# A change to a kernel

A Trainium2 kernel in raw Bass. Each change is traced through the code before it is run; then its result is given, and at the end why.

## The inputs

From the reference program:

~~~python
kernel_name = 'mk_audio_tower_d1_tok_audfeat256_r4_84e5c6'
~~~

The reference program's inputs, by name, type and shape:

~~~text
x: float32 [32, 256, 64]
L0_tok_w: float32 [64]
L0_tok_b: float32 [1]
L0_attn_Wq: float32 [64, 64]
L0_attn_bq: float32 [64]
L0_attn_Wk: float32 [64, 64]
L0_attn_bk: float32 [64]
L0_attn_Wv: float32 [64, 64]
L0_attn_bv: float32 [64]
L0_attn_Wo: float32 [64, 64]
L0_attn_bo: float32 [64]
L0_ffn_gamma: float32 [64]
L0_ffn_beta: float32 [64]
L0_ffn_Wr: float32 [64, 8]
L0_ffn_br: float32 [8]
L0_ffn_W1: float32 [8, 64, 128]
L0_ffn_b1: float32 [8, 128]
L0_ffn_W2: float32 [8, 128, 64]
L0_ffn_b2: float32 [8, 64]
~~~

## The kernel

This version passes the check below. Parts that the changes do not touch are left out, as marked.

~~~python
import concourse.bass as bass
from concourse import mybir
from concourse.alu_op_type import AluOpType as ALU
from contextlib import ExitStack
def audio_tower_kernel(
    nc: bass.Bass,
    x: bass.AP,
    tok_w: bass.AP,
    tok_b: bass.AP,
    Wq: bass.AP,
    bq: bass.AP,
    Wk: bass.AP,
    bk: bass.AP,
    Wv: bass.AP,
    bv: bass.AP,
    Wo: bass.AP,
    bo: bass.AP,
    gamma: bass.AP,
    beta: bass.AP,
    Wr: bass.AP,
    br: bass.AP,
    W1: bass.AP,
# ... lines 23 to 26 left out
):
# ... lines 28 to 31 left out
    ACT = mybir.ActivationFunctionType
    AX = mybir.AxisListType
    B, N, D = x.shape
    S = out.shape[1]
    P = 128
    T = N // P
    R = 2
    Q = S // R
    NE, HID = W1.shape[0], W1.shape[2]
    PAIRS = B // 2
    UNITS = PAIRS // 2
    TT = 2 * T
    G = 2 * R
    TU = 2 * G
    C = 2 * S
    VX = D + 2
    SCALE = float(D) ** -0.5
    EPS = 1e-5
    x_tiles = x.rearrange("b (t p) d -> p (b t) d", p=P)
    h_sorted = nc.dram_tensor("h_sorted", (B * N, D), fp32).ap()
# ... lines 52 to 54 left out
    with ctx:
        def sb(name, shape, dt=fp32):
            return ctx.enter_context(nc.sbuf_tensor(name, shape, dt))
        def sem(name):
            return ctx.enter_context(nc.semaphore(name))
        ident = sb("ident", [P, P])
        later = sb("later", [P, T * P])
        ones_bf = sb("ones_bf", [P, 1], bf16)
# ... lines 63 to 72 left out
        bqk_col = sb("bqk_col", [P, 1])
        bv_col = sb("bv_col", [D, 1])
        wqk_hi = sb("wqk_hi", [P, 2 * D], fp32r)
        wqk_lo = sb("wqk_lo", [P, 2 * D], fp32r)
        wvx_hi = sb("wvx_hi", [P, VX], fp32r)
        wvx_lo = sb("wvx_lo", [P, VX], fp32r)
# ... lines 79 to 98 left out
        X = sb("X", [P, B * T, D])
# ... lines 100 to 102 left out
        score = [sb(f"score{i}", [P, TT]) for i in range(2)]
        expneg = sb("expneg", [P, TT])
# ... lines 105 to 107 left out
        greater = sb("greater", [P, 2, (T + 1) * P], bf16)
# ... lines 109 to 120 left out
        zT = [sb(f"zT{i}", [P, C], fp32r) for i in range(2)]
        qk = [sb(f"qk{i}", [P, C]) for i in range(2)]
        k0 = [sb(f"k0_{i}", [P, C]) for i in range(2)]
# ... lines 124 to 126 left out
        E = [sb(f"E{i}", [Q, G, S]) for i in range(2)]
        den = [sb(f"den{i}", [Q, G]) for i in range(2)]
        ET = [sb(f"ET{i}", [Q, R * S]) for i in range(2)]
        OT = sb("OT", [P, S])
# ... lines 131 to 168 left out
        acc = [sb(f"acc{i}", [P, C]) for i in range(2)]
        y = sb("y", [Q, PAIRS, G, D])
        PS = [ctx.enter_context(nc.psum_tensor(f"PS{i}", [P, 512], fp32)) for i in range(8)]
        srow = PS[0]
        zT_ps = PS[1][:, 0:C]
        qk_ps = PS[2][:, 0:C]
        v_ps, csum_ps = PS[3][0:Q, 0:G * VX], PS[3][:, G * VX:G * VX + TT]
        S_ps = [PS[4], PS[5]]
        ET_ps = [PS[6], PS[7]]
        OT_ps = PS[6][:, 0:S]
        back_ps = PS[7][0:Q, 0:R * P]
# ... lines 180 to 182 left out
        aux_ps = PS[7]
        x_in = [sem(f"x_in{i}") for i in range(4)]
        cst_in, attn_in, ffn_in, w1_in = sem("cst_in"), sem("attn_in"), sem("ffn_in"), sem("w1_in")
        N_CST, N_ATTN, N_FFN, N_W1 = 3, 12, 9, 2
        pool_prep, pool_cst, pe_prep, act_prep, dve_prep = (
            sem("pool_prep"), sem("pool_cst"), sem("pe_prep"), sem("act_prep"), sem("dve_prep"))
        PRE = 6
        pre = sem("pre")
        expneg_ok, srow_ok, csum_ok = sem("expneg_ok"), sem("srow_ok"), sem("csum_ok")
        CMP, RANK = TT, 2
        cmp_ok, ranked = sem("cmp_ok"), sem("ranked")
        scattered = [sem(f"scattered{i}") for i in range(2)]
        h0_in = [sem(f"h0_in{i}") for i in range(2)]
        NRM = 4
        nrm = sem("nrm")
        hb_ok, sq_ok, rstd_ok, z_ok, zhi_ok, zlo_ok = (
            sem("hb_ok"), sem("sq_ok"), sem("rstd_ok"), sem("z_ok"), sem("zhi_ok"), sem("zlo_ok"))
        zTp_ok, zT_ok = sem("zTp_ok"), sem("zT_ok")
        qkv_ok, qk_ok, k0_ok, v_ok = sem("qkv_ok"), sem("qk_ok"), sem("k0_ok"), sem("v_ok")
        S_ok, max_ok, exp_ok = sem("S_ok"), sem("max_ok"), sem("exp_ok")
        MAX, SCL, FIN = 3, 3, 2
        scaled = sem("scaled")
        ETp_ok, ET_ok, OTp_ok, OT_ok, back_ok = (
            sem("ETp_ok"), sem("ET_ok"), sem("OTp_ok"), sem("OT_ok"), sem("back_ok"))
        h1_ok = sem("h1_ok")
        LN = 5
        ln, usq_ok, urstd_ok, uhi_ok, ulo_ok = (
            sem("ln"), sem("usq_ok"), sem("urstd_ok"), sem("uhi_ok"), sem("ulo_ok"))
        uTp_ok, uT_ok = sem("uTp_ok"), sem("uT_ok")
        lgp_ok = sem("lgp_ok")
        TOP = 23
        top, tanh_ok = sem("top"), sem("tanh_ok")
        mTp_ok, mT_ok = sem("mTp_ok"), sem("mT_ok")
        mbp_ok, mb_ok = sem("mbp_ok"), sem("mb_ok")
        hidp_ok, hid_ok, yp_ok, ye_ok, acc_ok = (
            sem("hidp_ok"), sem("hid_ok"), sem("yp_ok"), sem("ye_ok"), sem("acc_ok"))
        backB_ok, y_ok = sem("backB_ok"), sem("y_ok")
        stored = sem("stored")
        block = ctx.enter_context(nc.Block())
        def item(half, j, lag, count):
            m = half + (j - lag) // 2
            n = 2 * half + (j - lag)
            if isinstance(half, int) and not 0 <= n < count:
                return None
            return n, m, (j - lag) % 2
        A_LAG, B_LAG = 8, 3
        def run_a(eng, step):
            for s in range(A_LAG):
                step(s // 2, s % 2)
            with eng.Fori(A_LAG // 2, PAIRS // 2) as half:
                step(half, 0)
                step(half, 1)
            for s in range(PAIRS, PAIRS + A_LAG):
                step(s // 2, s % 2)
        def run_b(eng, step):
            for s in range(B_LAG + 1):
                step(s // 2, s % 2)
            with eng.Fori((B_LAG + 1) // 2, UNITS // 2) as half:
                step(half, 0)
                step(half, 1)
            for s in range(UNITS, UNITS + B_LAG):
                step(s // 2, s % 2)
        def first(n, k=1):
            return isinstance(n, int) and n < k
        @block.sync
        def _(sp):
# ... lines 249 to 260 left out
            sp.dma_start(wo_nat[:, :], Wo).then_inc(attn_in, 16)
            sp.dma_start(bqk_col[0:D, :], bq.unsqueeze(1)).then_inc(attn_in, 16)
            sp.dma_start(bqk_col[D:P, :], bk.unsqueeze(1)).then_inc(attn_in, 16)
            sp.dma_start(bv_col[:, :], bv.unsqueeze(1)).then_inc(attn_in, 16)
            sp.dma_start(vbias[:, D:D + 1], bq[0:1].partition_broadcast(Q)).then_inc(attn_in, 16)
            sp.dma_start(vbias[:, D + 1:VX], bk[0:1].partition_broadcast(Q)).then_inc(attn_in, 16)
            a, b = TT * cuts[3], TT * cuts[4]
            sp.dma_start(X[:, a:b, :], x_tiles[:, a:b, :]).then_inc(x_in[3], 16)
# ... lines 269 to 278 left out
            def step_a(half, j):
                it = item(half, j, 2, PAIRS)
                if it:
                    n, m, i = it
                    sp.wait_ge(scattered[i], 16 * TT * (m + 1))
                    sp.dma_start(H0[i][:, :, :].rearrange("p (b r) d -> p b (r d)", b=2),
                                 h_rows[:, bass.ds(2 * n, 2), :]).then_inc(h0_in[i], 16)
            run_a(sp, step_a)
            def step_b(half, j):
                it = item(half, j, 3, UNITS)
                if it:
                    n, m, i = it
                    sp.wait_ge(y_ok, n + 1)
                    sp.dma_start(out_rows[:, bass.ds(4 * n, 4), :],
                                 y[:, bass.ds(2 * n, 2), :, :].rearrange("p c (b r) d -> p (c b) (r d)", r=R))\
                        .then_inc(stored, 16)
# ... lines 295 to 297 left out
        def _(pool):
            pool.memset(ident[:, :], 0.0).then_inc(pool_prep, 1)
            pool.memset(later[:, :], 1.0).then_inc(pool_prep, 1)
            pool.memset(ones_bf[:, :], 1.0).then_inc(pool_prep, 1)
            pool.memset(neg_half[:, :], -0.5).then_inc(pool_prep, 1)
            pool.wait_ge(pool_prep, 4)
# ... lines 304 to 307 left out
            pool.iota(row_index[:, :], pattern=[[N, B], [P, T]], base=0, channel_multiplier=1,
                      allow_small_or_imprecise_dtypes=True).then_inc(pool_prep, 1)
            pool.iota(falling[:, :], pattern=[[-1, NE]], base=NE, channel_multiplier=0,
                      allow_small_or_imprecise_dtypes=True).then_inc(pool_prep, 1)
            for i in range(2):
                pool.memset(k0[i][:, :], 0.0).then_inc(pool_prep, 1)
                pool.memset(mT[i][:, :].bitcast(fp32), 0.0).then_inc(pool_prep, 1)
            pool.memset(pick[:, :, :, :], 0.0).then_inc(pool_prep, 1)
# ... lines 316 to 322 left out
            def step_a(half, j):
                send = item(half, j, 1, PAIRS)
                it = item(half, j, 3, PAIRS)
                if it:
                    n, m, i = it
                    pool.wait_ge(h0_in[i], 16 * (m + 1))
                    pool.wait_ge(pool_prep, POOL_PREP)
                    pool.tensor_tensor(H1[:, bass.ds(n, 1), :].rearrange("p a (g d) -> p (a g) d", d=D),
                                       H0[i][:, :, :], bo_bc[0:Q, None, :].to_broadcast([Q, G, D]), ALU.add)\
                        .then_inc(hb_ok, 1)
                it = item(half, j, 4, PAIRS)
                if it:
                    n, m, i = it
                    pool.wait_ge(zhi_ok, n + 1)
                    pool.tensor_tensor(zsplit[i][:, :, 1, :], z[:, :, :], zsplit[i][:, :, 0, :], ALU.subtract)\
                        .then_inc(zlo_ok, 1)
                if send:
                    pool.wait_ge(pre, PRE * (send[0] + 1))
                    pool.wait_ge(ranked, RANK * (send[0] + 1))
                    if not first(send[0], 2):
                        pool.wait_ge(hb_ok, send[0] - 1)
                it = item(half, j, 3, PAIRS)
                if it:
                    n, m, i = it
                    if not first(n):
                        pool.wait_ge(z_ok, n)
                    pool.wait_ge(nrm, NRM * (n + 1))
                    pool.tensor_tensor(rstd[:, :], hvar_eps[:, :], neg_half[:, 0:G], ALU.pow).then_inc(rstd_ok, 1)
                if send:
                    n, m, i = send
                    for t in range(TT):
                        pool.indirect_dma_start(
                            out=h_sorted[:, :],
                            out_offset=bass.IndirectOffsetOnAxis(ap=row_of[i][:, t:t + 1], axis=0),
                            in_=h[i][:, t, :], in_offset=None).then_inc(scattered[i], 16)
            run_a(pool, step_a)
            def step_b(half, j):
                nxt, main = item(half, j, 0, UNITS), item(half, j, 2, UNITS)
                for e in range(1, NE):
                    if main:
# ... lines 363 to 380 left out
        def _(act):
            act.wait_ge(pe_prep, 1)
            act.activation(wqk_hi[:, :], PS[0][:, 0:2 * D], ACT.Copy).then_inc(act_prep, 1)
            act.activation(woT[:, :], PS[1][0:D, 0:D], ACT.Copy).then_inc(act_prep, 1)
            act.wait_ge(pe_prep, 2)
            act.activation(wvx_hi[:, 0:D], PS[2][:, 0:D], ACT.Copy).then_inc(act_prep, 1)
            act.activation(wvx_hi[:, D:VX], PS[0][:, 0:D + 1:D], ACT.Copy).then_inc(act_prep, 1)
            act.activation(vbias[:, 0:D], PS[2][0:Q, D:2 * D], ACT.Copy).then_inc(act_prep, 1)
            act.wait_ge(dve_prep, 5)
            act.activation(w1_hi[:, :, :], w1_g[:, :, :], ACT.Copy).then_inc(act_prep, 1)
            act.wait_ge(pool_prep, POOL_PREP)
            act.activation(wr_split[:, 0, :], wr_g[:, :], ACT.Copy).then_inc(act_prep, 1)
            act.activation(spread[:, :, :], pick[:, :, :, :].rearrange("p e c d -> p e (c d)"), ACT.Copy)\
                .then_inc(act_prep, 1)
            def step_a(half, j):
                it = item(half, j, 5, PAIRS)
                if it:
                    n, m, i = it
                    act.wait_ge(zTp_ok, n + 1)
                    if not first(n, 2):
                        act.wait_ge(qkv_ok, n - 1)
                    act.activation(zT[i][:, :], zT_ps, ACT.Copy).then_inc(zT_ok, 1)
                it = item(half, j, 4, PAIRS)
                if it:
                    n, m, i = it
                    act.wait_ge(z_ok, n + 1)
                    if not first(n, 2):
                        act.wait_ge(zTp_ok, n - 1)
                        act.wait_ge(zlo_ok, n - 1)
                    act.activation(zsplit[i][:, :, 0, :], z[:, :, :], ACT.Copy).then_inc(zhi_ok, 1)
                it = item(half, j, 3, PAIRS)
                if it:
                    n, m, i = it
                    act.wait_ge(nrm, NRM * n + 2)
                    act.activation(sq[:, :, :], hc[:, :, :], ACT.Square, scale=D ** -0.5).then_inc(sq_ok, 1)
                it = item(half, j, 7, PAIRS)
                if it:
                    n, m, i = it
                    for b in range(2):
                        act.wait_ge(ETp_ok, 2 * n + b + 1)
                        if not first(n):
                            act.wait_ge(OTp_ok, n)
                        act.activation(ET[b][:, :], ET_ps[b][0:Q, 0:R * S], ACT.Copy).then_inc(ET_ok, 1)
                it = item(half, j, 0, PAIRS)
                if it:
                    n, m, i = it
                    act.wait_ge(pre, PRE * n + 3)
                    act.activation(expneg[:, :], score[i][:, :], ACT.Exp, scale=-1.0).then_inc(expneg_ok, 1)
                it = item(half, j, 6, PAIRS)
                if it:
                    n, m, i = it
                    act.wait_ge(max_ok, MAX * (n + 1))
                    if not first(n, 2):
                        act.wait_ge(ETp_ok, 2 * (n - 1))
                        act.wait_ge(scaled, SCL * (n - 1))
                    for g in range(G):
                        last = act.activation(E[i][:, g, :], S_ps[g // R][0:Q, (g % R) * S:(g % R + 1) * S],
                                              ACT.Exp, bias=nmax[i][:, g:g + 1], scale=SCALE,
                                              accum_out=den[i][:, g:g + 1])
                    last.then_inc(exp_ok, 1)
                it = item(half, j, 5, PAIRS)
                if it:
                    n, m, i = it
                    act.wait_ge(qkv_ok, n + 1)
                    if not first(n, 2):
                        act.wait_ge(S_ok, 2 * (n - 1))
                        act.wait_ge(k0_ok, n - 1)
                    act.activation(qk[i][:, :], qk_ps, ACT.Identity, bias=bqk_col[:, 0:1]).then_inc(qk_ok, 1)
                it = item(half, j, 7, PAIRS)
                if it:
                    n, m, i = it
                    act.wait_ge(OTp_ok, n + 1)
                    if not first(n):
                        act.wait_ge(back_ok, n)
                    act.activation(OT[:, :], OT_ps, ACT.Copy).then_inc(OT_ok, 1)
            run_a(act, step_a)
            def mix_out(it, e):
                n, m, i = it
                k = NE * n + e
                act.wait_ge(mbp_ok, k + 1)
                if not first(n) or e >= 2:
                    act.wait_ge(ye_ok, k - 1)
                act.activation(mb[e % 2][:, :], mb_ps[:, 0:C], ACT.Copy).then_inc(mb_ok, 1)
            def step_b(half, j):
                nxt, prep, main, prev = (item(half, j, lag, UNITS) for lag in range(4))
                for e in range(NE):
                    if main and e >= 1:
                        mix_out(main, e - 1)
                    if prev and e == 0:
                        mix_out(prev, NE - 1)
                    if nxt and e == 2:
                        n, m, i = nxt
                        act.wait_ge(ln, LN * n + 2)
                        act.activation(usq[:, :, :], uc[:, :, :], ACT.Square, scale=((1.0 + EPS) / D) ** 0.5)\
                            .then_inc(usq_ok, 1)
                    if main:
                        n, m, i = main
                        k = NE * n + e
                        for c in range(2):
# ... lines 480 to 482 left out
                            act.activation(hid[e % 2][c][:, :], hid_ps[e % 2][c][:, 0:C], ACT.Gelu,
                                           bias=b1_eff[:, e:e + 1]).then_inc(hid_ok, 1)
                    if prep and e < 2:
                        n, m, i = prep
                        act.wait_ge(uTp_ok, 2 * n + e + 1)
                        act.activation(uT[i][e][:, :], aux_ps[:, 0:C], ACT.Copy).then_inc(uT_ok, 1)
                    if main and e == 0:
                        n, m, i = main
                        act.wait_ge(mTp_ok, n + 1)
                        act.activation(mT[i][0:4 * NE, :], mb_ps[0:4 * NE, 0:C], ACT.Copy).then_inc(mT_ok, 1)
                    if prep and e == 5:
                        n, m, i = prep
                        act.wait_ge(top, TOP * n + 15)
                        act.activation(tanh[:, :], gap[:, :], ACT.Tanh, scale=0.5).then_inc(tanh_ok, 1)
                    if nxt and e == 6:
                        n, m, i = nxt
                        act.wait_ge(ln, LN * (n + 1))
                        if not first(n):
                            act.wait_ge(uTp_ok, 2 * n)
                        act.activation(usplit[:, :, 0, :], uz[:, :, :], ACT.Copy).then_inc(uhi_ok, 1)
            run_b(act, step_b)
        @block.tensor
        def _(pe):
# ... lines 506 to 510 left out
            pe.wait_ge(act_prep, 2)
            pe.matmul(PS[2][:, 0:D], wv_nat[:, :, :].rearrange("o c d -> o (c d)"), woT[:, :], start=True, stop=True)
            pe.matmul(PS[2][0:Q, D:2 * D], bv_col[:, 0:1].to_broadcast([D, Q]), woT[:, :],
                      start=True, stop=True).then_inc(pe_prep, 1)
            pe.wait_ge(ffn_in, 16 * N_FFN)
            pe.wait_ge(w1_in, 16 * (N_W1 + 1))
            for e in range(NE):
                pe.matmul(PS[3][:, e:e + 1], w1_raw[0:D, e, :], beta_col[:, :], start=True, stop=True)
            pe.matmul(PS[3][0:Q, 3 * NE:4 * NE], beta_col[:, 0:1].to_broadcast([D, Q]), wr_raw[0:D, :],
                      start=True, stop=True)
            pe.transpose(PS[3][:, NE:2 * NE], b1_nat[:, :], ident[0:NE, 0:NE])
            pe.transpose(PS[3][:, 2 * NE:3 * NE], b2_nat[:, :], ident[0:NE, 0:NE]).then_inc(pe_prep, 1)
            pe.wait_ge(act_prep, 5)
            pe.wait_ge(dve_prep, DVE_PREP_PSUM)
            def step_a(half, j):
                it = item(half, j, 6, PAIRS)
                if it:
                    n, m, i = it
                    pe.wait_ge(qk_ok, n + 1)
                    pe.wait_ge(k0_ok, n + 1)
                    if not first(n):
                        pe.wait_ge(exp_ok, n)
                    for b in range(2):
                        for qt in range(R):
                            c0 = b * S + qt * Q
                            last = pe.matmul(S_ps[b][0:Q, qt * S:(qt + 1) * S], qk[i][:, c0:c0 + Q],
                                             k0[i][:, b * S:(b + 1) * S], start=True, stop=True)
                        last.then_inc(S_ok, 1)
                beats, project = item(half, j, 1, PAIRS), item(half, j, 5, PAIRS)
                if beats:
                    n, m, i = beats
                    pe.wait_ge(cmp_ok, CMP * (n + 1))
                    v_before = item(half, j, 6, PAIRS)
                    if v_before:
                        pe.wait_ge(v_ok, v_before[0] + 1)
                    for b in range(2):
                        for t in range(T):
                            col = csum_ps[:, T * b + t:T * b + t + 1]
                            for a in range(t + 1):
                                c0 = a * T * P + (t - a) * P
                                last = pe.matmul(col, greater[:, b, c0:c0 + P], ones_bf[:, :],
                                                 start=(a == 0), stop=(a == t))
                    last.then_inc(csum_ok, 1)
                if project:
                    n, m, i = project
                    pe.wait_ge(zlo_ok, n + 1)
                    if not first(n):
                        pe.wait_ge(zT_ok, n)
                    for g in range(G):
                        last = pe.transpose(zT_ps[:, g * Q:(g + 1) * Q],
                                            zsplit[i][:, g, :, :].rearrange("p c d -> p (c d)").bitcast(fp32),
                                            ident[0:Q, 0:Q])
                    last.then_inc(zTp_ok, 1)
                it = item(half, j, 7, PAIRS)
                if it:
                    n, m, i = it
                    pe.wait_ge(exp_ok, n + 1)
                    if not first(n):
                        pe.wait_ge(OT_ok, n)
                    for b in range(2):
                        if b == 1 and not first(n):
                            pe.wait_ge(h1_ok, FIN * (n - 1) + 1)
                        for kt in range(R):
                            for qt in range(R):
                                last = pe.transpose(ET_ps[b][0:Q, kt * S + qt * Q:kt * S + (qt + 1) * Q],
                                                    E[i][:, R * b + qt, kt * Q:(kt + 1) * Q], ident[0:Q, 0:Q])
                        last.then_inc(ETp_ok, 1)
                if project:
                    n, m, i = project
                    pe.wait_ge(zT_ok, n + 1)
                    if not first(n):
                        pe.wait_ge(qk_ok, n)
                        pe.wait_ge(v_ok, n)
                    if beats:
                        pe.wait_ge(ranked, RANK * beats[0] + 1)
                    pe.matmul(qk_ps, wqk_hi[:, :], zT[i][:, :], start=True, stop=False)
                    pe.matmul(qk_ps, wqk_lo[:, :], zT[i][:, :], start=False, stop=True)
                    for g in range(G):
                        for w in (wvx_hi, wvx_lo):
                            last = pe.matmul(v_ps[:, g * VX:(g + 1) * VX], zT[i][:, g * Q:(g + 1) * Q], w[:, :],
                                             start=(w is wvx_hi), stop=(w is wvx_lo))
                    last.then_inc(qkv_ok, 1)
                it = item(half, j, 7, PAIRS)
                if it:
                    n, m, i = it
                    pe.wait_ge(v_ok, n + 1)
                    for b in range(2):
                        pe.wait_ge(ET_ok, 2 * n + b + 1)
                        for kt in range(R):
                            last = pe.matmul(OT_ps[b * D:(b + 1) * D, :], v[i][:, R * b + kt, 0:D],
                                             ET[b][:, kt * S:(kt + 1) * S], start=(kt == 0), stop=(kt == R - 1))
                    last.then_inc(OTp_ok, 1)
                it = item(half, j, 0, PAIRS)
                if it:
                    n, m, i = it
                    pe.wait_ge(pre, PRE * n + 3)
                    if not first(n):
                        pe.wait_ge(cmp_ok, CMP * n)
                    for t in range(TT):
                        last = pe.transpose(srow[:, t * P:(t + 1) * P],
                                            score[i][:, t:t + 1].to_broadcast([P, P]), ident[:, :])
                    last.then_inc(srow_ok, 1)
                it = item(half, j, 7, PAIRS)
                if it:
                    n, m, i = it
                    pe.wait_ge(OT_ok, n + 1)
                    pe.wait_ge(ET_ok, 2 * (n + 1))
                    for r in range(R):
                        last = pe.transpose(back_ps[:, r * P:(r + 1) * P], OT[:, r * Q:(r + 1) * Q], ident[:, :])
                    last.then_inc(back_ok, 1)
            run_a(pe, step_a)
            pe.wait_ge(h1_ok, FIN * PAIRS)
            pe.wait_ge(act_prep, ACT_PREP)
            pe.wait_ge(dve_prep, DVE_PREP)
            def step_b(half, j):
                prep, main, prev = (item(half, j, lag, UNITS) for lag in range(1, 4))
                for e in range(NE):
                    late, f = (main, e - 1) if e else (prev, NE - 1)
                    if late:
# ... lines 630 to 633 left out
                        if not first(n) or f:
                            pe.wait_ge(mb_ok, k)
                        pe.matmul(mb_ps[:, 0:C], spread[:, f, :], mT[i][:, :], start=True, stop=True)\
                            .then_inc(mbp_ok, 1)
                    if main:
# ... lines 639 to 642 left out
                        for w in (w1_hi, w1_lo):
                            for c in range(2):
                                last = pe.matmul(hid_ps[e % 2][c][:, 0:C], w[:, e, :], uT[i][c][:, :],
                                                 start=(w is w1_hi), stop=(w is w1_lo))
                                if w is w1_lo:
                                    last.then_inc(hidp_ok, 1)
# ... lines 649 to 707 left out
        def _(dve):
            dve.wait_ge(act_prep, 5)
            dve.tensor_tensor(wqk_lo[:, :], PS[0][:, 0:2 * D], wqk_hi[:, :], ALU.subtract).then_inc(dve_prep, 1)
            dve.tensor_tensor(wvx_lo[:, 0:D], PS[2][:, 0:D], wvx_hi[:, 0:D], ALU.subtract).then_inc(dve_prep, 1)
            dve.tensor_tensor(wvx_lo[:, D:VX], PS[0][:, 0:D + 1:D], wvx_hi[:, D:VX], ALU.subtract)\
                .then_inc(dve_prep, 1)
# ... lines 714 to 727 left out
            dve.wait_ge(cst_in, 16 * N_CST)
            def score_products(n, m, i):
                if isinstance(n, int) and n < 3:
                    dve.wait_ge(x_in[n], 16)
                elif isinstance(n, int) and n == 3:
                    dve.wait_ge(x_in[3], 16)
                dve.tensor_tensor(xw[:, :].rearrange("p (t d) -> p t d", d=D), X[:, bass.ds(TT * n, TT), :],
                                  w_bc[:, None, :].to_broadcast([P, TT, D]), ALU.mult).then_inc(pre, 1)
            def score_sum(n, m, i):
                dve.wait_ge(pre, PRE * n + 1)
                dve.tensor_reduce(ssum[:, :], xw[:, :].rearrange("p (t d) -> p t d", d=D), AX.X, ALU.add)\
                    .then_inc(pre, 1)
            def score_bias(n, m, i):
                dve.wait_ge(pre, PRE * n + 2)
                dve.tensor_scalar(score[i][:, :], ssum[:, :], b_col[:, 0:1], None, ALU.add).then_inc(pre, 1)
            def gate_one_plus(n, m, i):
                dve.wait_ge(expneg_ok, n + 1)
                dve.tensor_scalar(gate1[:, :], expneg[:, :], 1.0, None, ALU.add).then_inc(pre, 1)
            def gate_value(n, m, i):
                dve.wait_ge(pre, PRE * n + 4)
                dve.reciprocal(gate[:, :], gate1[:, :]).then_inc(pre, 1)
            def gated(n, m, i):
                dve.wait_ge(pre, PRE * n + 5)
                if not first(n, 2):
                    dve.wait_ge(scattered[i], 16 * TT * m)
                dve.tensor_tensor(h[i][:, :, :], X[:, bass.ds(TT * n, TT), :],
                                  gate[:, :, None].to_broadcast([P, TT, D]), ALU.mult).then_inc(pre, 1)
            def compare(n, m, i):
                dve.wait_ge(srow_ok, n + 1)
                if not first(n):
                    dve.wait_ge(csum_ok, n)
                    dve.wait_ge(ranked, RANK * n)
                for b in range(2):
                    for t in range(T):
                        c0, w = t * T * P, (T - t) * P
                        g = T * b + t
                        dve.scalar_tensor_tensor(
                            out=greater[:, b, c0:c0 + w], in0=srow[:, (g * P):(T * b + T) * P],
                            scalar=score[i][:, g:g + 1], in1=later[:, 0:w], op0=ALU.is_gt, op1=ALU.mult,
                            accum_out=rowsum[:, g:g + 1]).then_inc(cmp_ok, 1)
            def rank_less_index(n, m, i):
                dve.wait_ge(csum_ok, n + 1)
                dve.wait_ge(cmp_ok, CMP * (n + 1))
                dve.tensor_tensor(ahead[:, :], rowsum[:, :], csum_ps, ALU.subtract).then_inc(ranked, 1)
            def rank_row(n, m, i):
                dve.wait_ge(ranked, RANK * n + 1)
                if not first(n, 2):
                    dve.wait_ge(scattered[i], 16 * TT * m)
                dve.tensor_tensor(row_of[i][:, :], ahead[:, :], row_index[:, bass.ds(TT * n, TT)], ALU.add)\
                    .then_inc(ranked, 1)
            def norm_sum(n, m, i):
                dve.wait_ge(h0_in[i], 16 * (m + 1))
                dve.tensor_reduce(hsum[:, :], H0[i][:, :, :], AX.X, ALU.add).then_inc(nrm, 1)
            def norm_center(n, m, i):
                dve.wait_ge(nrm, NRM * n + 1)
                dve.scalar_tensor_tensor(out=hc[:, :, :], in0=hsum[:, :, None].to_broadcast([Q, G, D]),
                                         scalar=1.0 / D, in1=H0[i][:, :, :], op0=ALU.mult, op1=ALU.subtract)\
                    .then_inc(nrm, 1)
            def norm_var(n, m, i):
                dve.wait_ge(sq_ok, n + 1)
                dve.tensor_reduce(hvar[:, :], sq[:, :, :], AX.X, ALU.add).then_inc(nrm, 1)
            def norm_var_eps(n, m, i):
                dve.wait_ge(nrm, NRM * n + 3)
                dve.tensor_scalar(hvar_eps[:, :], hvar[:, :], EPS, None, ALU.add).then_inc(nrm, 1)
            def norm_z(n, m, i):
                dve.wait_ge(rstd_ok, n + 1)
                if not first(n):
                    dve.wait_ge(zlo_ok, n)
                dve.scalar_tensor_tensor(out=z[:, :, :], in0=hc[:, :, :], scalar=-1.0,
                                         in1=rstd[:, :, None].to_broadcast([Q, G, D]), op0=ALU.mult, op1=ALU.mult)\
                    .then_inc(z_ok, 1)
            def values(n, m, i):
                dve.wait_ge(qkv_ok, n + 1)
                if not first(n, 2):
                    dve.wait_ge(OTp_ok, n - 1)
                dve.tensor_tensor(v[i][:, :, :], v_ps.rearrange("p (g c) -> p g c", g=G),
                                  vbias[:, None, :].to_broadcast([Q, G, VX]), ALU.add).then_inc(v_ok, 1)
            def keys(n, m, i):
                dve.wait_ge(qk_ok, n + 1)
                if not first(n, 2):
                    dve.wait_ge(S_ok, 2 * (n - 1))
                dve.tensor_copy(k0[i][0:D, :], qk[i][D:P, :]).then_inc(k0_ok, 1)
            def row_max(n, m, i, b):
                dve.wait_ge(S_ok, 2 * n + b + 1)
                dve.tensor_reduce(smax[:, R * b:R * (b + 1)],
                                  S_ps[b][0:Q, 0:R * S].rearrange("p (r s) -> p r s", r=R), AX.X, ALU.max)\
                    .then_inc(max_ok, 1)
            def row_max_0(n, m, i):
                row_max(n, m, i, 0)
            def row_max_1(n, m, i):
                row_max(n, m, i, 1)
            def minus_max(n, m, i):
                dve.wait_ge(max_ok, MAX * n + 2)
                if not first(n, 2):
                    dve.wait_ge(exp_ok, n - 1)
                dve.tensor_scalar(nmax[i][:, :], smax[:, :], -SCALE, None, ALU.mult).then_inc(max_ok, 1)
            def one_over_den(n, m, i):
                dve.wait_ge(exp_ok, n + 1)
                dve.reciprocal(rden[:, :], den[i][:, :]).then_inc(scaled, 1)
            def mask_q(n, m, i):
                dve.wait_ge(scaled, SCL * n + 1)
                dve.wait_ge(v_ok, n + 1)
                dve.scalar_tensor_tensor(out=rden_q[:, :], in0=v[i][:, :, D], scalar=0.0, in1=rden[:, :],
                                         op0=ALU.not_equal, op1=ALU.mult).then_inc(scaled, 1)
            def mask_k(n, m, i):
                dve.wait_ge(scaled, SCL * n + 2)
                dve.scalar_tensor_tensor(out=rden_qk[i][:, :], in0=v[i][:, :, D + 1], scalar=0.0, in1=rden_q[:, :],
                                         op0=ALU.not_equal, op1=ALU.mult).then_inc(scaled, 1)
            def attention(n, m, i):
                dve.wait_ge(scaled, SCL * (n + 1))
                dve.wait_ge(back_ok, n + 1)
                for b in range(2):
                    last = dve.tensor_tensor(
                        attn[:, b, :, :], back_ps.rearrange("p (r b d) -> p b r d", r=R, b=2)[:, b, :, :],
                        rden_qk[i][:, R * b:R * (b + 1), None].to_broadcast([Q, R, D]), ALU.mult)
                last.then_inc(h1_ok, 1)
            def residual(n, m, i):
                dve.wait_ge(hb_ok, n + 1)
                dve.wait_ge(h1_ok, FIN * n + 1)
                H1n = H1[:, bass.ds(n, 1), :].rearrange("p a f -> p (a f)")
                dve.tensor_tensor(H1n, attn[:, :, :, :].rearrange("p b r d -> p (b r d)"), H1n, ALU.add)\
                    .then_inc(h1_ok, 1)
            def step_a(half, j):
                for stage, lag in (
                        (attention, 8), (norm_z, 4), (compare, 1), (residual, 8),
                        (score_products, 0), (norm_sum, 3), (score_sum, 0), (norm_center, 3),
                        (score_bias, 0), (one_over_den, 7), (row_max_0, 6), (rank_less_index, 1), (mask_q, 7),
                        (row_max_1, 6), (rank_row, 1), (mask_k, 7), (minus_max, 6), (gate_one_plus, 0),
                        (norm_var, 3), (gate_value, 0), (norm_var_eps, 3), (gated, 0), (keys, 5), (values, 5)):
                    it = item(half, j, lag, PAIRS)
                    if it:
                        stage(*it)
            dve.wait_ge(pool_prep, POOL_PREP)
            run_a(dve, step_a)
            def norm(it, part):
                n, m, i = it
                rows = H1[:, bass.ds(2 * n, 2), :].rearrange("p c (g d) -> p (c g) d", d=D)
                if part == 0:
                    dve.tensor_reduce(usum[:, :], rows, AX.X, ALU.add).then_inc(ln, 1)
                    dve.wait_ge(ln, LN * n + 1)
                    dve.scalar_tensor_tensor(out=uc[:, :, :], in0=usum[:, :, None].to_broadcast([Q, TU, D]),
# ... lines 869 to 882 left out
            def largest(done, src, top_, is_, pr_, pm_):
                dve.tensor_reduce(top_[:, :], src[:, :, :], AX.X, ALU.max).then_inc(top, 1)
                dve.wait_ge(top, done + 1)
                dve.tensor_tensor(is_[:, :, :], src[:, :, :], top_[:, :, None].to_broadcast([Q, TU, NE]),
                                  ALU.is_equal).then_inc(top, 1)
                dve.wait_ge(top, done + 2)
                dve.tensor_tensor(pr_[:, :, :], is_[:, :, :], falling[:, None, :].to_broadcast([Q, TU, NE]),
                                  ALU.mult).then_inc(top, 1)
                dve.wait_ge(top, done + 3)
                dve.tensor_reduce(pm_[:, :], pr_[:, :, :], AX.X, ALU.max).then_inc(top, 1)
            def route(it, part):
                n, m, i = it
                def bc(a):
                    return a[:, :, None].to_broadcast([Q, TU, NE])
                def flat(a):
                    return a[:, :, :].rearrange("p g e -> p (g e)")
# ... lines 899 to 982 left out
POOL_PREP = 8 + 4 + 1 + 2
ACT_PREP = 8
DVE_PREP_PSUM = 9
DVE_PREP = 11
_INS = ['x', 'L0_tok_w', 'L0_tok_b', 'L0_attn_Wq', 'L0_attn_bq', 'L0_attn_Wk', 'L0_attn_bk', 'L0_attn_Wv',
        'L0_attn_bv', 'L0_attn_Wo', 'L0_attn_bo', 'L0_ffn_gamma', 'L0_ffn_beta', 'L0_ffn_Wr', 'L0_ffn_br',
        'L0_ffn_W1', 'L0_ffn_b1', 'L0_ffn_W2', 'L0_ffn_b2']
KEPT = 0.8
def kernel(**inputs):
# ... lines 992 to 997 left out
    for name in _INS:
        a = _np.ascontiguousarray(inputs[name])
        arrays[f"in_{name}"] = a
        args.append(nc.dram_tensor(f"in_{name}", a.shape, _mybir.dt.from_np(a.dtype), kind="ExternalInput").ap())
    b, n, d = inputs['x'].shape
    args.append(nc.dram_tensor("out_0", (b, max(1, int(n * KEPT)), d), _mybir.dt.float32, kind="ExternalOutput").ap())
# ... lines 1004 to 1007 left out
~~~

## The check

Each version is built for the chip and then run in the instruction-level simulator with its race detector on. The run must end, and the outputs must be finite and agree with the reference within bounds. A version can fail by a data race, a semaphore race, a deadlock, NaN or inf, wrong values, a read of memory that it has not written, or a refusal by the build. The simulator fills memory that was never written with NaN and refuses most reads of bytes that still belong to an earlier tile.

## Change 1, to the kernel above

~~~diff
--- before.py
+++ after.py
@@ -198,7 +198,7 @@
         hb_ok, sq_ok, rstd_ok, z_ok, zhi_ok, zlo_ok = (
             sem("hb_ok"), sem("sq_ok"), sem("rstd_ok"), sem("z_ok"), sem("zhi_ok"), sem("zlo_ok"))
         zTp_ok, zT_ok = sem("zTp_ok"), sem("zT_ok")
-        qkv_ok, qk_ok, k0_ok, v_ok = sem("qkv_ok"), sem("qk_ok"), sem("k0_ok"), sem("v_ok")
+        qkp_ok, vp_ok, qk_ok, k0_ok, v_ok = sem("qkp_ok"), sem("vp_ok"), sem("qk_ok"), sem("k0_ok"), sem("v_ok")
         S_ok, max_ok, exp_ok = sem("S_ok"), sem("max_ok"), sem("exp_ok")
         MAX, SCL, FIN = 3, 3, 2
         scaled = sem("scaled")
@@ -398,8 +398,16 @@
                     n, m, i = it
                     act.wait_ge(zTp_ok, n + 1)
                     if not first(n, 2):
-                        act.wait_ge(qkv_ok, n - 1)
+                        act.wait_ge(vp_ok, n - 1)
                     act.activation(zT[i][:, :], zT_ps, ACT.Copy).then_inc(zT_ok, 1)
+                it = item(half, j, 7, PAIRS)
+                if it:
+                    n, m, i = it
+                    for b in range(2):
+                        act.wait_ge(ETp_ok, 2 * n + b + 1)
+                        if not first(n):
+                            act.wait_ge(OTp_ok, n)
+                        act.activation(ET[b][:, :], ET_ps[b][0:Q, 0:R * S], ACT.Copy).then_inc(ET_ok, 1)
                 it = item(half, j, 4, PAIRS)
                 if it:
                     n, m, i = it
@@ -408,24 +416,19 @@
                         act.wait_ge(zTp_ok, n - 1)
                         act.wait_ge(zlo_ok, n - 1)
                     act.activation(zsplit[i][:, :, 0, :], z[:, :, :], ACT.Copy).then_inc(zhi_ok, 1)
+                it = item(half, j, 5, PAIRS)
+                if it:
+                    n, m, i = it
+                    act.wait_ge(qkp_ok, n + 1)
+                    if not first(n, 2):
+                        act.wait_ge(S_ok, 2 * (n - 1))
+                    act.activation(qk[i][:, :], qk_ps, ACT.Identity, bias=bqk_col[:, 0:1]).then_inc(qk_ok, 1)
+                    act.activation(k0[i][0:D, :], qk_ps[D:P, :], ACT.Identity, bias=bqk_col[D:P, 0:1]).then_inc(k0_ok, 1)
                 it = item(half, j, 3, PAIRS)
                 if it:
                     n, m, i = it
                     act.wait_ge(nrm, NRM * n + 2)
                     act.activation(sq[:, :, :], hc[:, :, :], ACT.Square, scale=D ** -0.5).then_inc(sq_ok, 1)
-                it = item(half, j, 7, PAIRS)
-                if it:
-                    n, m, i = it
-                    for b in range(2):
-                        act.wait_ge(ETp_ok, 2 * n + b + 1)
-                        if not first(n):
-                            act.wait_ge(OTp_ok, n)
-                        act.activation(ET[b][:, :], ET_ps[b][0:Q, 0:R * S], ACT.Copy).then_inc(ET_ok, 1)
-                it = item(half, j, 0, PAIRS)
-                if it:
-                    n, m, i = it
-                    act.wait_ge(pre, PRE * n + 3)
-                    act.activation(expneg[:, :], score[i][:, :], ACT.Exp, scale=-1.0).then_inc(expneg_ok, 1)
                 it = item(half, j, 6, PAIRS)
                 if it:
                     n, m, i = it
@@ -438,14 +441,6 @@
                                               ACT.Exp, bias=nmax[i][:, g:g + 1], scale=SCALE,
                                               accum_out=den[i][:, g:g + 1])
                     last.then_inc(exp_ok, 1)
-                it = item(half, j, 5, PAIRS)
-                if it:
-                    n, m, i = it
-                    act.wait_ge(qkv_ok, n + 1)
-                    if not first(n, 2):
-                        act.wait_ge(S_ok, 2 * (n - 1))
-                        act.wait_ge(k0_ok, n - 1)
-                    act.activation(qk[i][:, :], qk_ps, ACT.Identity, bias=bqk_col[:, 0:1]).then_inc(qk_ok, 1)
                 it = item(half, j, 7, PAIRS)
                 if it:
                     n, m, i = it
@@ -453,6 +448,11 @@
                     if not first(n):
                         act.wait_ge(back_ok, n)
                     act.activation(OT[:, :], OT_ps, ACT.Copy).then_inc(OT_ok, 1)
+                it = item(half, j, 0, PAIRS)
+                if it:
+                    n, m, i = it
+                    act.wait_ge(pre, PRE * n + 3)
+                    act.activation(expneg[:, :], score[i][:, :], ACT.Exp, scale=-1.0).then_inc(expneg_ok, 1)
             run_a(act, step_a)
             def mix_out(it, e):
                 n, m, i = it
@@ -523,34 +523,7 @@
             pe.wait_ge(act_prep, 5)
             pe.wait_ge(dve_prep, DVE_PREP_PSUM)
             def step_a(half, j):
-                it = item(half, j, 6, PAIRS)
-                if it:
-                    n, m, i = it
-                    pe.wait_ge(qk_ok, n + 1)
-                    pe.wait_ge(k0_ok, n + 1)
-                    if not first(n):
-                        pe.wait_ge(exp_ok, n)
-                    for b in range(2):
-                        for qt in range(R):
-                            c0 = b * S + qt * Q
-                            last = pe.matmul(S_ps[b][0:Q, qt * S:(qt + 1) * S], qk[i][:, c0:c0 + Q],
-                                             k0[i][:, b * S:(b + 1) * S], start=True, stop=True)
-                        last.then_inc(S_ok, 1)
-                beats, project = item(half, j, 1, PAIRS), item(half, j, 5, PAIRS)
-                if beats:
-                    n, m, i = beats
-                    pe.wait_ge(cmp_ok, CMP * (n + 1))
-                    v_before = item(half, j, 6, PAIRS)
-                    if v_before:
-                        pe.wait_ge(v_ok, v_before[0] + 1)
-                    for b in range(2):
-                        for t in range(T):
-                            col = csum_ps[:, T * b + t:T * b + t + 1]
-                            for a in range(t + 1):
-                                c0 = a * T * P + (t - a) * P
-                                last = pe.matmul(col, greater[:, b, c0:c0 + P], ones_bf[:, :],
-                                                 start=(a == 0), stop=(a == t))
-                    last.then_inc(csum_ok, 1)
+                beats, project, before = (item(half, j, lag, PAIRS) for lag in (1, 5, 6))
                 if project:
                     n, m, i = project
                     pe.wait_ge(zlo_ok, n + 1)
@@ -575,21 +548,25 @@
                                 last = pe.transpose(ET_ps[b][0:Q, kt * S + qt * Q:kt * S + (qt + 1) * Q],
                                                     E[i][:, R * b + qt, kt * Q:(kt + 1) * Q], ident[0:Q, 0:Q])
                         last.then_inc(ETp_ok, 1)
+                if before:
+                    n, m, i = before
+                    pe.wait_ge(qk_ok, n + 1)
+                    pe.wait_ge(k0_ok, n + 1)
+                    if not first(n):
+                        pe.wait_ge(exp_ok, n)
+                    for b in range(2):
+                        for qt in range(R):
+                            c0 = b * S + qt * Q
+                            last = pe.matmul(S_ps[b][0:Q, qt * S:(qt + 1) * S], qk[i][:, c0:c0 + Q],
+                                             k0[i][:, b * S:(b + 1) * S], start=True, stop=True)
+                        last.then_inc(S_ok, 1)
                 if project:
                     n, m, i = project
                     pe.wait_ge(zT_ok, n + 1)
                     if not first(n):
-                        pe.wait_ge(qk_ok, n)
-                        pe.wait_ge(v_ok, n)
-                    if beats:
-                        pe.wait_ge(ranked, RANK * beats[0] + 1)
+                        pe.wait_ge(k0_ok, n)
                     pe.matmul(qk_ps, wqk_hi[:, :], zT[i][:, :], start=True, stop=False)
-                    pe.matmul(qk_ps, wqk_lo[:, :], zT[i][:, :], start=False, stop=True)
-                    for g in range(G):
-                        for w in (wvx_hi, wvx_lo):
-                            last = pe.matmul(v_ps[:, g * VX:(g + 1) * VX], zT[i][:, g * Q:(g + 1) * Q], w[:, :],
-                                             start=(w is wvx_hi), stop=(w is wvx_lo))
-                    last.then_inc(qkv_ok, 1)
+                    pe.matmul(qk_ps, wqk_lo[:, :], zT[i][:, :], start=False, stop=True).then_inc(qkp_ok, 1)
                 it = item(half, j, 7, PAIRS)
                 if it:
                     n, m, i = it
@@ -600,6 +577,30 @@
                             last = pe.matmul(OT_ps[b * D:(b + 1) * D, :], v[i][:, R * b + kt, 0:D],
                                              ET[b][:, kt * S:(kt + 1) * S], start=(kt == 0), stop=(kt == R - 1))
                     last.then_inc(OTp_ok, 1)
+                if beats:
+                    n, m, i = beats
+                    pe.wait_ge(cmp_ok, CMP * (n + 1))
+                    if before:
+                        pe.wait_ge(v_ok, before[0] + 1)
+                    for b in range(2):
+                        for t in range(T):
+                            col = csum_ps[:, T * b + t:T * b + t + 1]
+                            for a in range(t + 1):
+                                c0 = a * T * P + (t - a) * P
+                                last = pe.matmul(col, greater[:, b, c0:c0 + P], ones_bf[:, :],
+                                                 start=(a == 0), stop=(a == t))
+                    last.then_inc(csum_ok, 1)
+                if project:
+                    n, m, i = project
+                    if not first(n):
+                        pe.wait_ge(v_ok, n)
+                    if beats:
+                        pe.wait_ge(ranked, RANK * beats[0] + 1)
+                    for g in range(G):
+                        for w in (wvx_hi, wvx_lo):
+                            last = pe.matmul(v_ps[:, g * VX:(g + 1) * VX], zT[i][:, g * Q:(g + 1) * Q], w[:, :],
+                                             start=(w is wvx_hi), stop=(w is wvx_lo))
+                    last.then_inc(vp_ok, 1)
                 it = item(half, j, 0, PAIRS)
                 if it:
                     n, m, i = it
@@ -797,16 +798,11 @@
                                          in1=rstd[:, :, None].to_broadcast([Q, G, D]), op0=ALU.mult, op1=ALU.mult)\
                     .then_inc(z_ok, 1)
             def values(n, m, i):
-                dve.wait_ge(qkv_ok, n + 1)
+                dve.wait_ge(vp_ok, n + 1)
                 if not first(n, 2):
                     dve.wait_ge(OTp_ok, n - 1)
                 dve.tensor_tensor(v[i][:, :, :], v_ps.rearrange("p (g c) -> p g c", g=G),
                                   vbias[:, None, :].to_broadcast([Q, G, VX]), ALU.add).then_inc(v_ok, 1)
-            def keys(n, m, i):
-                dve.wait_ge(qk_ok, n + 1)
-                if not first(n, 2):
-                    dve.wait_ge(S_ok, 2 * (n - 1))
-                dve.tensor_copy(k0[i][0:D, :], qk[i][D:P, :]).then_inc(k0_ok, 1)
             def row_max(n, m, i, b):
                 dve.wait_ge(S_ok, 2 * n + b + 1)
                 dve.tensor_reduce(smax[:, R * b:R * (b + 1)],
@@ -849,11 +845,11 @@
                     .then_inc(h1_ok, 1)
             def step_a(half, j):
                 for stage, lag in (
-                        (attention, 8), (norm_z, 4), (compare, 1), (residual, 8),
-                        (score_products, 0), (norm_sum, 3), (score_sum, 0), (norm_center, 3),
-                        (score_bias, 0), (one_over_den, 7), (row_max_0, 6), (rank_less_index, 1), (mask_q, 7),
-                        (row_max_1, 6), (rank_row, 1), (mask_k, 7), (minus_max, 6), (gate_one_plus, 0),
-                        (norm_var, 3), (gate_value, 0), (norm_var_eps, 3), (gated, 0), (keys, 5), (values, 5)):
+                        (attention, 8), (norm_z, 4), (compare, 1), (row_max_0, 6), (row_max_1, 6),
+                        (norm_sum, 3), (minus_max, 6), (norm_center, 3), (score_products, 0),
+                        (rank_less_index, 1), (score_sum, 0), (rank_row, 1), (score_bias, 0),
+                        (one_over_den, 7), (norm_var, 3), (mask_q, 7), (residual, 8), (norm_var_eps, 3),
+                        (mask_k, 7), (gate_one_plus, 0), (values, 5), (gate_value, 0), (gated, 0)):
                     it = item(half, j, lag, PAIRS)
                     if it:
                         stage(*it)
~~~

### Trace

1. The diff, hunk by hunk.
   - Semaphores: `qkv_ok` becomes `qkp_ok` and `vp_ok`.
   - ACT `step_a`: `zT` copy gated on `vp_ok`; ET copies moved up; `qk` moved up; new activation writes `k0[i][0:D, :]` from `qk_ps[D:P, :]` and increments `k0_ok`; `expneg` moved last.
   - PE `step_a`: the S matmuls (PS[4], PS[5]) move after the ET transposes; the projection splits into qk (PS[2]) and v (PS[3]), with OT and csum between; waits on `qk_ok`, n are replaced by `k0_ok`, n.
   - DVE: `values` waits `vp_ok`; `keys` is removed; the stage order changes.

2. Names. `qkp_ok` has one incrementer, the second qk matmul. `vp_ok` has one, the last v matmul. `k0_ok` now has only ACT. All printed uses of `qkv_ok` are replaced. Later lines of `kernel`, `norm`, `route` and `step_b` are partly left out; nothing printed there names the old semaphore. One more semaphore leaves the total below the 256 on the core, of which some are reserved.

3. Is `activation(k0[i][0:D, :], qk_ps[D:P, :], ..., bias=bqk_col[D:P, 0:1])` legal? P = 2D, so D = 64. Input and bias start at partition 64, output at 0, each 64 partitions, a plain dim-0 range. ScalarE reads PSUM and writes SBUF; dtype is fp32. The removed `tensor_copy` made the same partition move on another engine. The Trainium skill states no rule tying ScalarE's input partitions to its output partitions, so a small doubt remains. Bias rows D:P hold bk, already read by the `qk` activation through `bqk_col[:, 0:1]`. The value is qk_ps + bk, which is what `qk[i][D:P]` held.

4. Who writes the rest of `k0`? `pool.memset(k0[i][:, :], 0.0)` covers all rows. ACT passed `act.wait_ge(pool_prep, POOL_PREP)` in its prologue, so its write follows the memset. PE reads rows D:P after `pe.wait_ge(k0_ok, n + 1)`, which carries that order.

5. Overwrites of `qk[i]` and `k0[i]`. Their only remaining readers are the S matmuls. For n = 2, ACT waits S_ok >= 2, both batches of pair 0, before writing slot 0. For n = 9 it waits 16, pairs 0 to 7. The dropped `k0_ok` wait guarded the DVE read of `qk`, which is gone.

6. PS[2] reuse. PE writes pair n after k0_ok >= n. Does that cover the `qk` read too? The `k0` activation follows `qk` on ScalarE, whose queue is strict FIFO, and the Trainium skill page on PSUM says engine-attached updates fire on completion. Pair n-1 has therefore left PS[2]. `qkp_ok` sits on the closing matmul, so ACT does not read while PE writes.

7. `zT[i]` slots. For pair n ACT waits vp_ok >= n-1, meaning the v matmuls of pair n-2 finished; its qk matmuls were earlier in PE order, and matmuls complete in program order. v of pair n reads `zT[i]` after PE passed zT_ok >= n+1 at the qk block. The `zT` write at n = 2 needs vp_ok 1.

8. PS[3], shared by csum and v. In step s = 6, csum of pair 5 waits v_ok >= 1, so `values` of pair 0 has read the bank. At s = 5 `before` is None and no v exists yet. The v matmuls then wait ranked >= 2·4+1 = 9 at s = 5 (beats n = 4), so DVE has read csum. In the tail, without beats, `pe.wait_ge(v_ok, n)` stands. Can a start flag wipe an open group? Each csum column group and each v group closes before the next begins, and the bits alone are cleared. No partial sum is open across the split.

9. Deadlock, steady step s = 10. PE: transposes of pair 5 need Pool's zlo from s = 9. ET of pair 3 needs exp_ok 4 (s = 9), OT_ok 3, and h1_ok >= 2·2+1 = 5, given by `attention` of pair 2, first on DVE this step; that needs back_ok 3 from s = 9. S of pair 4 needs qk_ok and k0_ok 5 from s = 9, exp_ok 4. The qk matmuls need zT_ok 6, ACT's first block, itself fed by PE's first. OT of pair 3 needs ET_ok 8, ACT's second block. csum of pair 9 needs `compare`, third on DVE.

10. Same step, DVE: `row_max_0/1` need S_ok from PE's third block, which waits on nothing later in DVE than `attention`. `norm_sum` of pair 7 needs h0_in, whose scatter was issued by Pool at s = 8. `rank_less_index` needs csum; `score_bias` then frees PE's srow block. `norm_var` needs sq_ok.

11. Same step, ACT: zsplit needs z_ok from DVE's second stage; qk/k0 need qkp_ok 6; sq needs `norm_center`; exp needs `minus_max`; OT needs PE's OT matmuls; expneg needs `score_bias`. None of these points back at `norm_var` or later. `gate_one_plus` needs expneg; `values` needs vp_ok, whose v matmuls need ranked and v_ok of pair 4. PE's back transposes need OT_ok 4. Every edge goes forward; no cycle.

12. Prologue and tail. At s = 0 only `score_*`, srow, expneg and gates run: ACT's last block waits pre 3, DVE's `gate_one_plus` waits expneg_ok 1. At the final s = PAIRS+7 only lag 8 remains, with back_ok PAIRS already given. In the middle loop, starting at s = 8, lag-7 items have n = 1 and lag-5 items n = 3, so non-first waits are valid. At s = 7, pair 0 skips them through `first(n)`.

13. Pool. `hb` of pair s-3, zlo of s-4 (zhi from ACT's third block), then ranked for s-1, then nrm for s-3, then scatter. DVE reaches `norm_var_eps` without any Pool result of this step except z-side ones from s-1; `residual` needs hb_ok of pair s-8, long met.

14. Reordered DVE buffers. `values` of pair s-5 overwrites `v` read by `mask_q` and `mask_k` of pair s-7. The new list has `(mask_k, 7)` before `(values, 5)` on the same FIFO engine, and OTp_ok >= n-1 covers PE's read. `norm_z` still precedes `norm_center`, which overwrites `hc`; ACT's read of `hc` was closed by `norm_var` of the previous pair.

15. Counters `pre`, `nrm`, `max_ok`, `scaled`, `ranked`, `h1_ok` depend on order within a stage family. pre: products, sum, bias, one_plus, value, gated, unchanged. max_ok: max_0, max_1, minus. nrm: sum, center, var, eps. scaled: den, q, k. ranked and h1_ok also unchanged. Producers are single-engine, and each dependent DVE read keeps its semaphore wait.

16. ACT moves. `expneg` overwrites data read by `gate_one_plus` of pair n-1; pre >= 6n+3 implies that gate ran. `sq` overwrites data read by `norm_var` n-1; nrm >= 4n+2 covers it. `score[i]` is rewritten two pairs later, after DVE has waited both srow_ok and expneg_ok for that pair. `E[i]`, `den[i]` and `nmax[i]` waits are untouched.

17. PS[4..7]. S of pair n waits exp_ok n, and exp itself waited max_ok 3n, so both readers are done. PS[6] and PS[7] keep OT_ok, ET_ok and h1_ok waits. Before phase B, PE still waits `h1_ok` FIN * PAIRS; the last S matmuls waited k0_ok, so PS[2] is drained.

18. No fault is found. The riskiest new access is ACT's `k0` read of PS[2] against the next qk matmul, closed by `pe.wait_ge(k0_ok, n)`; the residual doubt is the partition-shifted activation. The forecast is that the version passes.

Verdict before the run: it passes the check (chance of passing: 88 in 100).

### Result

The version failed with a data race.

~~~text
RaceCondition: Single-core race (core 0)
WRITE(v0) without proper synchronization with prior op READ(v0) which is DVE instruction #133, but this WRITE is only synchronized with DVE instructions through #131.
Prior Instruction I-3733 : DVE TensorScalarPtr wait:S[scaled]>=2 out=[dt.float32@rden_qk0_set:[[4, 102], [1, 4]]] in=[dt.float32@v0_set+65:[[264, 102], [66, 4]], 0, dt.float32@rden_q_set:[[4, 102], [1, 4]]] op0=AluOpType.not_equal reverse0=False op1=AluOpType.mult reverse1=False apply_transpose=False is_tensor_scalar_addr=False is_scalar_tensor_tensor=True is_tensor_tensor_scan=False negate_second_output=False  update:S[scaled]++1
Current Instruction I-3738 : DVE TensorTensor wait:S[OTp_ok]>=1 out=[dt.float32@v0_set:[[264, 102], [1, 264]]] in=[dt.float32@PS3_set:[[512, 102], [1, 264]], dt.float32@vbias_set:[[66, 102], [0, 4], [1, 66]]] op=AluOpType.add  update:S[v_ok]++1
~~~

## Trying a fix

The message sets READ(v0) by DVE #133, which waits `scaled` >= 2 and writes rden_qk0, against a write by `values` under `OTp_ok` >= 1. That is `mask_k` of pair 0 against `values` of pair 2, both at s = 7. #131 is `mask_q`, the only later point that `mask_k`'s own wait supplies. The new stage list leaves only `gate_one_plus` between `mask_k` and `values`, and neither it nor `values` waits on `mask_k`. In the old list `gate_value` came between and waited for `gate_one_plus`, itself after `mask_k`. Queue order alone is not completion. `values` of pair n must wait for the third `scaled` count of pair n-2, which is SCL * (n - 1). A wait beside `OTp_ok` states this and keeps the new order. The other printed DVE overwrites keep a covering wait.

~~~diff
--- before.py
+++ after.py
@@ -801,4 +801,5 @@
                 dve.wait_ge(vp_ok, n + 1)
                 if not first(n, 2):
+                    dve.wait_ge(scaled, SCL * (n - 1))
                     dve.wait_ge(OTp_ok, n - 1)
                 dve.tensor_tensor(v[i][:, :, :], v_ps.rearrange("p (g c) -> p g c", g=G),
~~~

At n = 2 the wait asks `scaled` for 3, the count `mask_k` of pair 0 gives; each later pair asks 3 more. That `mask_k` stands earlier in the same DVE step, so the wait cannot block itself, in the tail included. `attn`, `rden`, `rden_q` and `hc` are covered by existing waits. What remains is a race in left-out lines or a fault in the second phase that this one hid. Chance of passing: 90 in 100.

The patched version passed the check.

The pass bears out the cause and the wait. It is real order, taken from completion of `mask_k`, so the patch cures the fault; the patched version was not run on a chip. It keeps the whole change and gives up only the overlap of `values` with an unfinished `mask_k`. Moving `gate_value` back before `values` would not do alone: the steps from s = PAIRS on have no lag-0 stage.

## Why change 1 failed

The deciding rule comes from the message: a DVE write needs a wait or an explicit drain that covers the earlier DVE read, and queue order alone does not count.

Before the change there were several covers. One was `gate_value`. Another was `norm_var_eps`, which waited for `norm_var`, then issued after `mask_k`. A third also held in the tail: `keys` waited `qk_ok`, and ACT made that count after its exp block, which waits for `minus_max`, issued after `mask_k`. The change put `gate_value` after `values`, put `norm_var` and `minus_max` before `mask_k`, removed `keys` and moved ACT's `qk` block before exp.

Chip harm is unclear (not run). The Trainium skill's VectorE page measures stale same-engine read-after-write, which one intervening op removes; this case is write-after-read. The queue is strict FIFO and `gate_one_plus` intervenes at step 7, so harm there is unlikely.

The trace in hindsight. Step 14 reached the exact pair and closed it wrongly: "The new list has `(mask_k, 7)` before `(values, 5)` on the same FIFO engine". It took issue order on DVE as ordering a read against a later write.

`OTp_ok` could not help, since the OT matmuls depend on `v_ok` and `ET_ok`, not on `mask_k`.

The same step's `hc` argument is also incomplete. For `norm_z` against `norm_center`, the closing line is `dve.wait_ge(nrm, NRM * n + 1)`: it proves `norm_sum` complete, and that was issued after `norm_z`. The patched version passes with that line as it was.

Step 15 checked counter order and dependent reads, but not overwrites. Step 5 asked only what the `k0_ok` wait and `keys` guarded directly, not what order they passed on to `values`. Step 18's "No fault is found" and its choice of the `k0` read as riskiest fall with step 14.

To carry over. When stages on one VectorE queue are reordered, check each overwrite of a buffer that an earlier stage reads. Find the wait, direct or through an instruction issued after the reader, that proves the read complete, because program order does not satisfy this race checker.
